# A change to a kernel

A Trainium2 kernel in Tile. Each change is traced through the code before it is run; then its result is given, and at the end why.

## The inputs

From the reference program:

~~~python
kernel_name = 'mk_seq_preln_d1_jaxref_r8_71c02e'
~~~

The reference program's inputs, by name, type and shape:

~~~text
L0_attn_x: float32 [2, 1024, 256]
L0_attn_q_kernel: float32 [256, 256]
L0_attn_k_kernel: float32 [256, 64]
L0_attn_v_kernel: float32 [256, 64]
L0_attn_out_kernel: float32 [256, 256]
L0_ffn_gate_w: float32 [60, 256]
L0_ffn_shared_gate_w: float32 [1, 256]
L0_ffn_w13: float32 [60, 352, 256]
L0_ffn_w2: float32 [60, 256, 176]
L0_ffn_se_gate_up_w: float32 [1408, 256]
L0_ffn_se_down_w: float32 [256, 704]
~~~

## The kernel

This version passes the check below. Parts that the changes do not touch are left out, as marked.

~~~python
from contextlib import ExitStack
import concourse.bass as bass
import concourse.tile as tile
from concourse import mybir
from concourse.masks import make_identity
from concourse._compat import with_exitstack
F32 = mybir.dt.float32
BF16 = mybir.dt.bfloat16
I32 = mybir.dt.int32
AF = mybir.ActivationFunctionType
ALU = mybir.AluOpType
AX = mybir.AxisListType
PSUM = bass.MemoryType.PSUM
P = 128
B, T, C = 2, 1024, 256
NT = B * T // P
TPB = T // P
NH, NKV, H = 16, 4, 16
G = NH // NKV
CC = C // P
QB = 512
NQ = T // QB
E, I = 60, 176
ISH = 704
NC2 = -(-ISH // P)
TOPK = 4
IB = I - P
W1C = 2 * P + 64 + IB
LN_EPS = 1e-5
RMS_EPS = 1e-6
FB = 512
RB = 4
SE = 8
CAPS = [208] * (SE + 6) + [176] * 10 + [160] * 8 + [144] * 6 + [128] * 22
CAP = max(CAPS)
SP = CAP // 2
ES = NT * P
OB = -(-(ES - min(CAPS)) // P)
SLT, TOK = C, C + TOPK
XA = 4
XR = C + 16
NEWTON = 3
LEAD = 2**18
NONE = 1e6
# ... lines 45 to 59 left out
):
# ... lines 61 to 63 left out
    def pool(name, bufs, side="left", space=None):
        kw = {"side": side} if space is None else {"space": space}
        s = ExitStack()
        return s.enter_context(tc.tile_pool(name=name, bufs=bufs, reuse_waits="tile", **kw)), s
    const = ctx.enter_context(tc.tile_pool(name="const", bufs=1, side="left"))
    small = ctx.enter_context(tc.tile_pool(name="small", bufs=4, side="left"))
    wpool = ctx.enter_context(tc.tile_pool(name="wpool", bufs=SE, side="left"))
    acc = const.tile([P, NT, C], F32, name="acc")
    ident = const.tile([P, P], F32, name="ident")
    wgate_sb = const.tile([P, CC, E + 1], F32, name="wgate_sb")
    dram = ctx.enter_context(tc.tile_pool(name="dram", bufs=1, space=bass.MemoryType.DRAM))
    xg = dram.tile([E * ES + 2 * P, XR], F32, name="xg")
    yt = dram.tile([TOPK * NT * P, C], F32, name="yt")
    def row_stats(src, mv, i):
        st = small.tile([P, nc.vector.BN_STATS_DIM], F32, tag="st", name=f"st{i}")
        nc.vector.bn_stats(st, src)
        nc.vector.bn_aggr(mv, st)
    def rsqrt_of(dst, var, eps, n):
        rows = eps if isinstance(eps, tuple) else (eps,)
        dims = [P, n] if len(rows) == 1 else [P, len(rows), n]
        v = small.tile(dims, F32, tag=f"rs_v{len(rows)}", name="rs_v")
        y = small.tile(dims, F32, tag=f"rs_y{len(rows)}", name="rs_y")
        t = small.tile(dims, F32, tag=f"rs_t{len(rows)}", name="rs_t")
        if len(rows) == 1:
            nc.vector.tensor_scalar_add(v, var, eps)
        else:
            for k, f in enumerate(rows):
                nc.vector.tensor_scalar_add(v[:, k, :], var[:, k, :], f)
        nc.vector.tensor_scalar(
            y.bitcast(I32), v.bitcast(I32), -0.5, 1597463007.0, ALU.mult, ALU.add
        )
        for k in range(NEWTON):
            nc.vector.tensor_mul(t, y, y)
            nc.vector.scalar_tensor_tensor(t, t, -0.5, v, ALU.mult, ALU.mult)
            nc.vector.scalar_tensor_tensor(
                dst if k == NEWTON - 1 else y, t, 1.5, y, ALU.add, ALU.mult
            )
    for a, b in ((0, 2), (2, 4), (4, 8), (8, NT)):
        nc.sync.dma_start(acc[:, a:b, :], xt[:, a:b, :])
    make_identity(nc, ident)
    ends_of, ends_s = pool("ends", 1, "right")
    att, att_s = pool("att", 1, "right")
    pj, pj_s = pool("pj", 2, "right")
    wqkv_sb = pj.tile([P, CC, NH * H + 2 * NKV * H], F32, name="wqkv_sb", bufs=1)
    nc.scalar.dma_start(wqkv_sb, wqkv.rearrange("(c p) n -> p c n", p=P))
    rope_sb = pj.tile([P, TPB, 2 * H], F32, name="rope_sb", bufs=1)
    nc.scalar.dma_start(rope_sb, rope)
    odd_sb = const.tile([P, 1], I32, name="odd_sb")
    nc.sync.dma_start(odd_sb, odd)
    wout_sb = ends_of.tile([P, G // 2, C], F32, name="wout_sb")
    nc.sync.dma_start(wout_sb, wout)
    nc.sync.dma_start(wgate_sb, wgate.rearrange("(c p) n -> p c n", p=P))
    tri_sb = const.tile([P, P], F32, name="tri_sb")
    nc.sync.dma_start(tri_sb, tri)
    qpad = [pj.tile([P, G, NKV, 32], F32, name=f"qpad{i}", bufs=1) for i in range(2)]
    kpad = [pj.tile([P, RB, NKV, 32], F32, name=f"kpad{i}", bufs=1) for i in range(2)]
    vaug = att.tile([P, NT, NKV, 3 * H], F32, name="vaug")
    for t in (kpad[0], qpad[0], qpad[1]):
        nc.gpsimd.memset(t, 0.0)
    nc.gpsimd.memset(vaug[:, :, :, H : 2 * H], 1.0)
    nc.gpsimd.memset(kpad[1], 0.0)
    void = pj.tile([SP, 2, XR], F32, name="void", bufs=1)
    nc.gpsimd.memset(void, 0.0)
    nc.gpsimd.memset(void[:, :, TOK : TOK + 1], NONE)
    for e in range(E):
        rows = xg[e * ES : e * ES + CAP, :].rearrange("(t p) c -> p t c", p=SP)
        nc.sync.dma_start(rows, void)
    ws = []
    for e in range(SE):
        ws.append(wpool.tile([P, CC * W1C + 2 * C], F32, tag="w", name=f"w{e}"))
        nc.sync.dma_start(ws[e], wexp[e])
    zero = pj.tile([P, 2, C], F32, name="zero", bufs=1)
    nc.gpsimd.memset(zero, 0.0)
    for i in range(TOPK * NT // 2):
        rows = yt[2 * i * P : 2 * (i + 1) * P, :].rearrange("(t p) c -> p t c", p=P)
        nc.sync.dma_start(rows, zero)
    base = const.tile([P, E], F32, name="base")
    slotid = const.tile([P, E, 2], F32, name="slotid")
    keyrow = const.tile([P, E], F32, name="keyrow")
    keycol = const.tile([E, 1], F32, name="keycol")
    down = const.tile([E, E], F32, name="down")
    expno = const.tile([E, P], F32, name="expno")
    slot1 = const.tile([P, 1], F32, name="slot1")
    rowno = const.tile([P, OB], F32, name="rowno")
    kplace = const.tile([P, TOPK], F32, name="kplace")
    tokno = const.tile([P, NT], F32, name="tokno")
    for t, pattern, first, by_row in (
        (base, [[ES, E]], 1, 0),
        (keyrow[:, 0:SE], [[-1, SE]], SE, 0),
# ... lines 153 to 158 left out
        (rowno, [[P, OB]], 0, 1),
        (kplace, [[NT * P, TOPK]], 0, 0),
        (tokno, [[P, NT]], 0, 1),
    ):
        nc.gpsimd.iota(
            t,
            pattern,
            base=first,
            channel_multiplier=by_row,
            allow_small_or_imprecise_dtypes=True,
        )
    for t in (keyrow[:, 0:SE], keycol[0:SE, :]):
        nc.gpsimd.tensor_scalar(t, t, LEAD, LEAD, ALU.mult, ALU.add)
    tri_b = const.tile([P, P], BF16, name="tri_b")
    nc.gpsimd.tensor_copy(tri_b, tri_sb)
    ones_b = const.tile([P, P], BF16, name="ones_b")
    nc.gpsimd.memset(ones_b, 1.0)
    ones_f = const.tile([E, P], F32, name="ones_f")
    nc.gpsimd.memset(ones_f, 1.0)
    pad = const.tile([P, RB, 8 - TOPK], F32, name="pad")
    for f in range(8 - TOPK):
        nc.gpsimd.memset(pad[:, :, f : f + 1], -1.0 - f)
    took = const.tile([P, NT, E], BF16, name="took")
    before = const.tile([P, NT + 1, E], BF16, name="before")
    nc.gpsimd.memset(before[:, 0, :], 0.0)
    mv2 = const.tile([P, NT, 2], F32, name="mv2")
    rstd2 = const.tile([P, NT], F32, name="rstd2")
    sg = const.tile([P, NT], F32, name="sg")
    wk = const.tile([P, NT, TOPK], F32, name="wk")
    cnt = const.tile([P, E], F32, name="cnt")
    nblk = const.tile([1, E + 1], I32, name="nblk")
    over = const.tile([P, E], F32, name="over")
    cap0 = const.tile([1, E], I32, name="cap0")
    start = const.tile([P, E], F32, name="start")
    byrank = const.tile([1, E], I32, name="byrank")
    mv = const.tile([P, NT, 2], F32, name="mv")
    rstd = const.tile([P, NT], F32, name="rstd")
    ss = const.tile([P, 2, NT], F32, name="ss")
    rqk = const.tile([P, 2, NT], F32, name="rqk")
    qk0, qk0_s = pool("qk0", 1, "left")
    qT = [(qk0, att)[b].tile([P, G, T], F32, name=f"qT{b}") for b in range(B)]
    kT = [(qk0, att)[b].tile([P, T], F32, name=f"kT{b}") for b in range(B)]
# ... lines 201 to 203 left out
    def bank(n, name):
        return ps_misc.tile([P, n], F32, tag="misc", name=name)
    def any_bank(n, name):
        return ps_sc.tile([P, 2 * QB], F32, tag="sc", name=name)[:, 0:n]
    def project(tiles, bank, first):
        copy = nc.scalar.copy if first else nc.vector.tensor_copy
        of = slice(tiles[0], tiles[-1] + 1)
        set_ = tiles[0] // RB
        b, c0 = tiles[0] // TPB, tiles[0] % TPB * P
        hh = H // 2
        turns = ((0, hh, H), (hh, 0, H + hh))
        for k, i in enumerate(tiles):
            row_stats(acc[:, i, :], mv[:, i, :], i)
            if k % 2 and not first:
                yield
        rsqrt_of(rstd[:, of], mv[:, of, 1], LN_EPS, RB)
        if not first:
            yield
        xn, xnT = {}, {}
        for k, i in enumerate(tiles):
            xn[i] = pj.tile([P, C], F32, tag="xn", bufs=RB, name=f"xn{i}")
            nc.vector.tensor_scalar(
                xn[i], acc[:, i, :], mv[:, i, 0:1], rstd[:, i : i + 1], ALU.subtract, ALU.mult
            )
        yield
        for k in range(0, RB, 2):
            tp = bank(2 * CC * P, f"xtp{tiles[k]}").rearrange("p (t c n) -> p t c n", t=2, c=CC)
            for t in range(2):
                for c in range(CC):
                    nc.tensor.transpose(
                        tp[:, t, c, :], xn[tiles[k + t]][:, c * P : (c + 1) * P], ident
                    )
            both = pj.tile([P, 2, CC, P], F32, tag="xnT", name=f"xnT{tiles[k]}")
            copy(both, tp)
            for t in range(2):
                xnT[tiles[k + t]] = both[:, t]
            yield
        rope_of = rope_sb[:, tiles[0] % TPB : tiles[0] % TPB + RB, :]
        u = pj.tile([P, RB, G + 1, NKV, H], F32, tag="u", name=f"u{set_}")
        t2 = pj.tile([P, RB, NH, H], F32, tag="t2", name=f"t2_{set_}")
        def heads(k):
            return u[:, k, 0:G].rearrange("p j g h -> p (j g) h")
        def cos(k, n):
            return rope_of[:, k, None, 0:H].to_broadcast([P, n, H])
        def turn(k):
            q1 = pj.tile([P, NH, H], F32, tag="q1", name=f"q1_{tiles[k]}")
            nc.vector.tensor_tensor(q1, heads(k), cos(k, NH), ALU.mult)
            nc.vector.tensor_add(t2[:, k], q1, t2[:, k])
        for k, i in enumerate(tiles):
            pq = bank(384, f"pq{i}")
            for c in range(CC):
                nc.tensor.matmul(
                    pq, lhsT=xnT[i][:, c, :], rhs=wqkv_sb[:, c, :], start=c == 0, stop=c == CC - 1
                )
            nc.vector.tensor_copy(u[:, k].rearrange("p j g h -> p (j g h)"), pq[:, 0:320])
            nc.vector.tensor_copy(
                vaug[:, i].rearrange("p g (w h) -> p g w h", w=3)[:, :, 0:3:2, :],
                pq[:, 320:384]
                .rearrange("p (g w h) -> p g w h", g=NKV, w=1)
                .to_broadcast([P, NKV, 2, H]),
            )
            for s, (part, f) in enumerate(
                ((u[:, k, 0:G], 1.0 / (NH * H)), (u[:, k, G], 0.25))
            ):
                sq = pj.tile([P, G, NKV, H], F32, tag="sq", bufs=1, name=f"sq{i}_{s}")
                sq = sq if s == 0 else sq[:, 0]
                if first:
                    nc.scalar.activation(
                        sq, part, AF.Square, scale=f**0.5, accum_out=ss[:, s, i : i + 1]
                    )
                else:
                    nc.vector.scalar_tensor_tensor(
                        sq, part, f, part, ALU.mult, ALU.mult, accum_out=ss[:, s, i : i + 1]
                    )
            for to, fr, s0 in turns:
                nc.gpsimd.tensor_tensor(
                    t2[:, k, :, to : to + hh],
                    heads(k)[:, :, fr : fr + hh],
                    rope_of[:, k, None, s0 : s0 + hh].to_broadcast([P, NH, hh]),
                    ALU.mult,
                )
            if first and k:
                turn(k - 1)
            yield
        k1 = pj.tile([P, RB, NKV, H], F32, tag="k1", bufs=1, name=f"k1_{set_}")
        k2 = pj.tile([P, RB, NKV, H], F32, tag="k2", bufs=1, name=f"k2_{set_}")
        nc.vector.tensor_tensor(
            k1, u[:, :, G], rope_of[:, :, None, 0:H].to_broadcast([P, RB, NKV, H]), ALU.mult
        )
        for to, fr, s0 in turns:
            nc.vector.tensor_tensor(
                k2[:, :, :, to : to + hh],
                u[:, :, G, :, fr : fr + hh],
                rope_of[:, :, None, s0 : s0 + hh].to_broadcast([P, RB, NKV, hh]),
                ALU.mult,
            )
        nc.vector.tensor_add(kpad[set_ % 2][:, :, :, 0:H], k1, k2)
        if first:
            turn(RB - 1)
        tp = bank(RB * P, f"ktp{set_}").rearrange("p (t n) -> p t n", t=RB)
        for k in range(RB):
            nc.tensor.transpose(
                tp[:, k, :], kpad[set_ % 2][:, k].rearrange("p g h -> p (g h)"), ident
            )
        copy(kT[b][:, c0 : c0 + RB * P], tp.rearrange("p t n -> p (t n)"))
        rsqrt_of(rqk[:, :, of], ss[:, :, of], (RMS_EPS, H * RMS_EPS), RB)
        yield
        def queries(k):
            i = tiles[k]
            rq = rqk[:, 0, i : i + 1]
            to = qpad[i % 2][:, :, :, 0:H].rearrange("p j g h -> p (j g) h")
            if first:
                nc.vector.tensor_scalar_mul(to, t2[:, k], rq)
                return
            q1 = pj.tile([P, NH, H], F32, tag="q1", name=f"q1_{i}")
            nc.vector.scalar_tensor_tensor(q1, heads(k), rq, cos(k, NH), ALU.mult, ALU.mult)
            nc.vector.scalar_tensor_tensor(to, t2[:, k], rq, q1, ALU.mult, ALU.add)
        queries(0)
        if not first:
            yield
        for k, i in enumerate(tiles):
            tp = bank(G * P, f"qtp{i}").rearrange("p (j n) -> p j n", j=G)
            for j in range(G):
                nc.tensor.transpose(
                    tp[:, j, :], qpad[i % 2][:, j].rearrange("p g h -> p (g h)"), ident
                )
            copy(qT[b][:, :, c0 + k * P : c0 + (k + 1) * P], tp)
            if k + 1 < RB:
                queries(k + 1)
                yield
    def scores(b, qb, jp, jj, s):
        t0, s0, j = qb * QB, s * P, 2 * jp + jj
        scs = []
        for half in range(2):
            sc = ps_sc.tile([P, 2, QB], F32, tag="sc", name="sc")
            scs.append(sc)
            for gg in range(2):
                r = 32 * (2 * half + gg)
                nc.tensor.matmul(
                    sc[:, gg, :],
                    lhsT=kT[b][r : r + 32, s0 : s0 + P],
                    rhs=qT[b][r : r + 32, j, t0 : t0 + QB],
                    start=True,
                    stop=True,
                )
        es = []
        i = b * TPB + s
        for sc in scs:
            ex = att.tile([P, 2, QB], F32, tag="ex", bufs=4, name="ex")
            nc.scalar.activation(ex, sc, AF.Exp, scale=rqk[:, 1, i : i + 1])
            es.append(ex)
        return es
    SWAP = [(m + H) % 32 for m in range(32)]
    slow = []
    later = []
    num = den = None
    def group_end(av, encT, jp, jj):
        nonlocal num, den
        if jj == 0:
            num = ends_of.tile([P, QB], F32, tag="num", bufs=2, name="num")
            den = ends_of.tile([P, QB], F32, tag="den", bufs=2, name="den")
            nc.vector.tensor_copy(num, av)
            slow.append(lambda d=den, n=num: nc.vector.stream_shuffle(d, n, SWAP))
            return
        while slow:
            slow.pop(0)()
        n, d = num, den
        den2 = ends_of.tile([P, QB], F32, tag="den2", bufs=1, name="den2")
        nc.vector.copy_predicated(n, odd_sb.to_broadcast([P, QB]), av)
        nc.vector.stream_shuffle(den2, av, SWAP)
        slow.append(lambda: nc.vector.copy_predicated(d, odd_sb.to_broadcast([P, QB]), den2))
        for c in range(0, QB, P):
            slow.append(lambda c=c: nc.vector.reciprocal(d[:, c : c + P], d[:, c : c + P]))
        slow.append(lambda: nc.vector.tensor_mul(encT[:, jp, :], n, d))
    def out_step(i, t, encT):
        def step():
            po = bank(2 * C, f"po{i}").rearrange("p (t c) -> p t c", t=2)
            for k in range(2):
                for jp in range(G // 2):
                    nc.tensor.matmul(
                        po[:, k, :],
                        lhsT=encT[:, jp, (t + k) * P : (t + k + 1) * P],
                        rhs=wout_sb[:, jp, :],
                        start=jp == 0,
                        stop=jp == G // 2 - 1,
                    )
            nc.vector.tensor_add(acc[:, i : i + 2, :], po, acc[:, i : i + 2, :])
        return step
    scatters = []
    def route(n, tiles, gap, copy, paced):
        nt = len(tiles)
        of_n = slice(tiles[0], tiles[-1] + 1)
        def rtile(tag, width):
            return rw.tile([P, RB, width], F32, tag=tag, name=f"{tag}{n}")[:, 0:nt, :]
        for k, i in enumerate(tiles):
            row_stats(acc[:, i, :], mv2[:, i, :], i)
            if k % 2:
                yield
        rsqrt_of(rstd2[:, of_n], mv2[:, of_n, 1], LN_EPS, nt)
        yield
        for i in tiles:
            nc.vector.tensor_scalar(
                xs[:, i, 0:C],
                acc[:, i, :],
                mv2[:, i, 0:1],
                rstd2[:, i : i + 1],
                ALU.subtract,
                ALU.mult,
            )
        nc.gpsimd.tensor_copy(xs[:, of_n, TOK], tokno[:, of_n])
        yield
        lg = rtile("lg", E + 1)
        for k in range(0, nt, 2):
            tp = bank(2 * CC * P, f"tp2_{tiles[k]}").rearrange("p (c t n) -> p c t n", c=CC, t=2)
            for t in range(2):
                for c in range(CC):
                    nc.tensor.transpose(
                        tp[:, c, t, :], xs[:, tiles[k + t], c * P : (c + 1) * P], ident
                    )
            copy(
                x2T[:, :, tiles[k] * P : (tiles[k] + 2) * P],
                tp.rearrange("p c t n -> p c (t n)"),
            )
            yield
        lp = bank(nt * 64, f"lg{n}").rearrange("p (t e) -> p t e", t=nt)
        for t, i in enumerate(tiles):
            for c in range(CC):
                nc.tensor.matmul(
                    lp[:, t, 0 : E + 1],
                    lhsT=x2T[:, c, i * P : (i + 1) * P],
# ... lines 434 to 438 left out
        nmx = small.tile([P, RB], F32, tag="nmx", name=f"nmx{n}")[:, 0:nt]
        nc.vector.tensor_reduce(nmx, lg[:, :, 0:E], AX.X, ALU.max)
        ex = rtile("rex", E)
        nc.vector.tensor_tensor(
            ex, lg[:, :, 0:E], nmx[:, :, None].to_broadcast([P, nt, E]), ALU.subtract
        )
        nc.scalar.activation(ex, ex, AF.Exp)
        nc.scalar.activation(sg[:, of_n], lg[:, :, E], AF.Exp, scale=-1.0)
        nc.vector.tensor_scalar_add(sg[:, of_n], sg[:, of_n], 1.0)
        nc.vector.reciprocal(sg[:, of_n], sg[:, of_n])
        yield
        sm = small.tile([P, RB], F32, tag="sm", name=f"sm{n}")[:, 0:nt]
# ... lines 451 to 471 left out
        for _ in range(gap):
# ... lines 473 to 496 left out
        def send(t, k, n):
            i = tiles[t]
            at_ = const.tile([P, n], I32, name=f"idx{i}_{k}")
# ... lines 500 to 521 left out
        def weigh(t, i):
            hit = rw.tile([P, E], F32, tag="hit", name=f"hit{n}")
            for k in range(TOPK):
                nc.vector.scalar_tensor_tensor(
                    hit,
                    slot[:, t, :],
                    at[:, t, k : k + 1],
                    cw[:, t, :],
                    ALU.is_equal,
                    ALU.mult,
                    accum_out=wk[:, i, k : k + 1],
                )
# ... lines 534 to 536 left out
    def count(bank):
# ... lines 538 to 553 left out
        ahead_of = rk.tile([E, E], F32, name="ahead_of")
        nc.vector.tensor_scalar(ahead_of, keyrow[0:E, :], keycol, 1.0, ALU.is_lt, ALU.mult)
        behind_it = rk.tile([E, 1], F32, name="behind_it")
        nc.vector.tensor_reduce(behind_it, ahead_of, AX.X, ALU.add)
        has = rk.tile([E, E], F32, name="has")
        nc.vector.tensor_scalar(has, down, behind_it, 1.0, ALU.is_equal, ALU.mult)
        key["ahead_of"], key["has"] = ahead_of, has
    def ranks(bank):
# ... lines 562 to 576 left out
        rank = rk.tile([P, E], F32, name="rank")
        nc.vector.tensor_copy(rank, who[:, E : 2 * E])
        caps = rk.tile([P, E], F32, name="caps")
        nc.vector.memset(caps, float(min(CAPS)))
        for r in range(1, E):
            if CAPS[r] < CAPS[r - 1]:
                step = rk.tile([P, E], F32, name=f"step{r}")
# ... lines 584 to 590 left out
        more = rk.tile([1, E, OB], F32, name="more_b")
# ... lines 592 to 597 left out
        blks = rk.tile([1, E + 1], F32, name="blks")
# ... lines 599 to 602 left out
    def shared(blocks, sw, ps_sg, ps_so):
        def ups(n, hs):
            for m in range(NC2):
                last = m == NC2 - 1
                ps = []
                for part in range(1 if last else 2):
                    p = ps_sg.tile([P, FB], F32, tag=f"sg{part}", name=f"sg{n}_{m}_{part}")
# ... lines 610 to 627 left out
        def downs(n, hs):
            for t in range(FB // P):
                i = n * (FB // P) + t
                po = ps_so.tile([P, C], F32, tag="so", name=f"so{i}")
# ... lines 632 to 646 left out
        for n in blocks:
            hs = sw.tile([P, NC2, FB], F32, tag="hs", name=f"hs{n}")
# ... lines 649 to 654 left out
    def up(xT, w, h, n, ps_gu, name):
        ab = ps_gu.tile([P, 2, P * 2], F32, tag="gua", name=f"gua{name}")
        ps = {"ga": ab[:, 0, :], "ua": ab[:, 1, :]}
        ps["gub"] = ps_gu.tile([P, P * 2], F32, tag="gub", name=f"gub{name}")
        for part, c0, m in (("ga", 0, P), ("ua", P, P), ("gub", 2 * P, 64 + IB)):
# ... lines 660 to 672 left out
    def send_back(y, at):
        s = nc.gpsimd.indirect_dma_start(
            out=yt[:, :],
            out_offset=bass.IndirectOffsetOnAxis(ap=at, axis=0),
            in_=y,
            in_offset=None,
            bounds_check=TOPK * NT * P - 1,
            oob_is_err=False,
        )
        if scattered:
            tc.declare_no_dep(s.ins, group="back", reason="rows of their own")
        tc.add_to_no_dep_group("back", s.ins)
        scattered.append(s)
    def place(dst, rows, me):
        n = rows.shape[0]
        k0 = small.tile([n, 1], F32, tag="k0", name="k0")
        hit = small.tile([n, TOPK], F32, tag="wh", name="wh")
        nc.vector.scalar_tensor_tensor(
            hit, rows[:, SLT : SLT + TOPK], me, kplace[0:n, :], ALU.is_equal, ALU.mult,
            accum_out=k0,
        )
        nc.vector.tensor_add(dst, k0, rows[:, TOK : TOK + 1])
    order = [
        (b, qb, jp, jj, s)
# ... lines 697 to 699 left out
        for jj in range(2)
        for s in range(TPB)
    ]
    with tc.manual_schedule(engines={mybir.EngineType.PE}), ExitStack() as both:
# ... lines 704 to 707 left out
        )
        def warm(n):
            to = bank(P, "warm")
            for _ in range(n):
                nc.tensor.matmul(to, lhsT=ident, rhs=ident, start=True, stop=True)
        warm(24)
        early = project(range(RB), any_bank, True)
        late = project(range(RB, TPB), bank, False)
        for _ in range(3):
            next(early)
        for _ in range(2):
            next(late)
        for _ in range(RB):
            next(early)
        warm(8)
        next(early)
        warm(12)
        for _ in early:
            pass
        R = len(order)
        RQ = R // (B * NQ)
        behind = [(0, late)]
        for k in (2, 3):
            behind.append((0, project(range(k * RB, (k + 1) * RB), bank, False)))
        ends = []
        def fill(r):
            if ends and ends[0][0] <= r:
                ends.pop(0)[1]()
                return
            while behind and behind[0][0] <= r:
                try:
                    next(behind[0][1])
                    return
                except StopIteration:
                    behind.pop(0)
        encT = av = None
        ahead = scores(*order[0])
        for _ in range(2):
            next(late)
        for r, (b, qb, jp, jj, s) in enumerate(order):
            if r == R // B:
                for _, steps in behind:
                    assert next(steps, R) == R
                behind.clear()
                pj_s.close()
                qk0_s.close()
                fc, fc_s = pool("fc", 1, "left")
                xs = fc.tile([P, NT, XR], F32, name="xs")
                nc.gpsimd.memset(xs[:, :, C:XR], 0.0)
                x2T = fc.tile([P, CC, NT * P], F32, name="x2T")
                ws1_sb = fc.tile([P, CC, 2 * ISH], F32, name="ws1_sb")
                nc.sync.dma_start(ws1_sb, ws1.rearrange("(c p) n -> p c n", p=P))
                ws2_sb = fc.tile([P, NC2, C], F32, name="ws2_sb")
                nc.sync.dma_start(ws2_sb, ws2.rearrange("(c p) n -> p c n", p=P))
                rw, rw_s = pool("rw", 2, "left")
                for n in range(B * NQ - 1):
                    tiles = range(n * RB, (n + 1) * RB)
                    behind.append(
                        ((n + 1) * RQ + 8, route(n, tiles, 3, nc.vector.tensor_copy, True))
# ... lines 767 to 770 left out
            fill(r)
            if jp == 0 and jj == 0 and s == 0:
                encT = ends_of.tile(
                    [P, G // 2, QB], F32, tag="encT", bufs=1, name=f"encT{b}_{qb}"
                )
            if s == 0:
                av = ps_av.tile([P, QB], F32, tag="av", name=f"av{b}_{qb}_{jp}_{jj}")
            for g in range(NKV):
                nc.tensor.matmul(
                    av[32 * g : 32 * g + 32, :],
                    lhsT=vaug[:, b * TPB + s, g, H * jj : H * jj + 32],
                    rhs=es[g // 2][:, g % 2, :],
                    start=s == 0,
                    stop=s == TPB - 1,
                )
            for _ in range((1, 1, 2)[r] if r < 3 else 0):
                fill(r)
            if s == TPB - 1:
                group_end(av, encT, jp, jj)
                if jp == 1 and jj == 1:
                    for t in range(0, QB // P, 2):
                        i = (b * T + qb * QB) // P + t
                        ends.append((r + (9 if r + 1 < R else 5), out_step(i, t, encT)))
            elif slow:
                slow.pop(0)()
            if later:
# ... lines 797 to 805 left out
        ps_m2, ps_m2_s = pool("ps_m2", 1, space=PSUM)
        turns = [0]
        def bank(n, name):
            turns[0] += 1
            of = (ps_misc, ps_m2)[turns[0] % 2]
            return of.tile([P, n], F32, tag="misc", name=name)
        sw, sw_s = pool("sw", 2, "left")
        ps_sg, ps_sg_s = pool("ps_sg", 2, space=PSUM)
        ps_so, ps_so_s = pool("ps_so", 2, space=PSUM)
        h = RB // 2
        rest = [
            route(NT // RB - 1 + k, range(NT - RB + k * h, NT - RB + (k + 1) * h), 3, nc.scalar.copy, False)
            for k in range(2)
        ]
        for _, steps in behind:
            for _ in steps:
                pass
        blocks = range(NT * P // FB)
        half = len(blocks) // 2
        went = 0
        for r, _ in enumerate(shared(blocks[:half], sw, ps_sg, ps_so)):
            for _ in range(2 if r >= 3 else 1):
                if ends:
                    fill(R + r)
                elif r >= 5:
                    next(rest[went % 2], None)
                    went += 1
# ... lines 833 to 841 left out
        hbuf = [eh.tile([P, 2, CAP], F32, name=f"hbuf{i}") for i in range(3)]
# ... lines 843 to 849 left out
        def tile_of(cap):
            return (cap // 2, 2) if cap > P else (cap, 1)
        def rows_of(r, no):
            rows, n = tile_of(CAPS[r])
            xe = ew.tile([P, 2, XR], F32, tag="xe", bufs=XA + 3, name=f"xe{r}")[0:rows, 0:n, :]
            nc.sync.dma_start(
                xe, xg[bass.ds(no * ES, CAPS[r]), :].rearrange("(t p) c -> p t c", p=rows)
            )
            return xe
        def weights_of(no, r):
            w = wpool.tile([P, CC * W1C + 2 * C], F32, tag="w", name=f"w{r}")
            nc.sync.dma_start(w, wexp[bass.ds(no, 1)].rearrange("o p c -> p (o c)"))
            return w
        def expert_at(r):
            if r < SE:
                return r
            return nc.values_load(
                byrank[0:1, r : r + 1],
                engines=(mybir.EngineType.SP,),
                min_val=0,
                max_val=E - 1,
            )
        def turned(r, xe):
            rows, n = tile_of(CAPS[r])
            tp = ps_x.tile([P, CC, CAP], F32, tag="tpe", name=f"tpe{r}")[:, :, 0 : CAPS[r]]
# ... lines 875 to 881 left out
            xT = ew.tile([P, CC, CAP], F32, tag="xT", name=f"xT{r}")[:, :, 0 : CAPS[r]]
            nc.vector.tensor_copy(xT, tp)
            return xT
        def second(r, w, h, xe):
            rows, n = tile_of(CAPS[r])
            dst = ew.tile([P, 2], I32, tag="dst", name=f"dst{r}")[0:rows, :]
            for t in range(n):
                place(dst[:, t : t + 1], xe[:, t, :], slotid[0:rows, r, t : t + 1])
            po = ps_y.tile([P, 2, C], F32, tag="ye", name=f"ye{r}")[0:rows, 0:n, :]
            ys = ew.tile([P, 2, C], F32, tag="ys", name=f"ys{r}")[0:rows, 0:n, :]
# ... lines 892 to 912 left out
        ):
            def spare(n, name):
                return ps_x.tile([P, 2 * CAP], F32, tag="tpe", name=name)[:, 0:n]
            nos = {}
            xes = {}
            def bring(k):
                r = turn_of[k]
                if r not in nos:
                    nos[r] = expert_at(r)
                ws.append(weights_of(nos[r], r))
# ... lines 923 to 948 left out
    def over_block(e, j, c0, w):
        r0 = nc.snap(e * ES + c0 + j * P)
        xo = ew.tile([P, XR], F32, tag="xo", bufs=1, name="xo")
        nc.sync.dma_start(xo, xg[bass.ds(r0, P), :])
        ok = small.tile([P, 1], I32, tag="ok", name="ok")
        nc.vector.tensor_tensor(ok, rowno[:, bass.ds(j, 1)], over[:, bass.ds(e, 1)], ALU.is_lt)
        xz = ew.tile([P, XR], F32, tag="xz", bufs=1, name="xz")
# ... lines 956 to 958 left out
        me = small.tile([P, 1], F32, tag="me", name="me")
        nc.vector.tensor_add(me, rowno[:, bass.ds(j, 1)], start[:, bass.ds(e, 1)])
        dst = ew.tile([P, 1], I32, tag="dst", name="dst_o")
        place(dst, xz, me)
        tp = ps_x.tile([P, CC, P], F32, tag="tpe", name="tpe_o")
        for c in range(CC):
            nc.tensor.transpose(tp[:, c, :], xz[:, c * P : (c + 1) * P], ident)
        xT = ew.tile([P, CC, P], F32, tag="xT", name="xT_o")
# ... lines 967 to 969 left out
        po = ps_y.tile([P, C], F32, tag="ye", name="ye_o")
# ... lines 971 to 978 left out
        ys = ew.tile([P, C], F32, tag="ys", name="ys_o")
# ... lines 980 to 982 left out
    with tc.If(most > 0):
        with tc.For_i(0, E) as e:
            n_e = nc.values_load(nblk[0:1, bass.ds(e, 1)], min_val=0, max_val=OB)
            with tc.If(n_e > 0):
                w = wpool.tile([P, CC * W1C + 2 * C], F32, tag="w", name="w_o")
# ... lines 988 to 999 left out
    def gather(i):
        got = gw.tile([P, TOPK, C], F32, tag="got", name=f"got{i}")
        rows = yt.rearrange("(k n p) c -> n p k c", k=TOPK, p=P)
        nc.sync.dma_start(got, rows[i])
        for k in range(TOPK):
            nc.vector.scalar_tensor_tensor(
                acc[:, i, :], got[:, k, :], wk[:, i, k : k + 1], acc[:, i, :], ALU.mult, ALU.add
            )
    with tc.manual_schedule(engines={mybir.EngineType.PE, mybir.EngineType.DVE}):
        todo = list(range(NT))
        for r, _ in enumerate(shared(blocks[half:], sw, ps_sg, ps_so)):
# ... lines 1011 to 1063 left out
def kernel(**inputs):
# ... lines 1065 to 1069 left out
    for name, a in _laid_out(inputs).items():
        a = np.ascontiguousarray(a)
        arrays[f"in_{name}_dram"] = a
        args.append(
            nc.dram_tensor(
# ... lines 1075 to 1077 left out
    args.append(nc.dram_tensor("out_0_dram", (B, T, C), F32, kind="ExternalOutput").ap())
# ... lines 1079 to 1083 left out
~~~

## The check

Each version is built for the chip and then run in the instruction-level simulator with its race detector on. The run must end, and the outputs must be finite and agree with the reference within bounds. A version can fail by a data race, a semaphore race, a deadlock, NaN or inf, wrong values, a read of memory that it has not written, or a refusal by the build. The simulator fills memory that was never written with NaN and refuses most reads of bytes that still belong to an earlier tile. Tile gives a tile its slot at its first write; tiles of one tag take their slots in the order in which the code first writes them, while other ready work may be reordered; a deadlock over slots is found when the kernel is built.

## Change 1, to the kernel above

~~~diff
--- before.py
+++ after.py
@@ -78,17 +78,11 @@
         st = small.tile([P, nc.vector.BN_STATS_DIM], F32, tag="st", name=f"st{i}")
         nc.vector.bn_stats(st, src)
         nc.vector.bn_aggr(mv, st)
-    def rsqrt_of(dst, var, eps, n):
-        rows = eps if isinstance(eps, tuple) else (eps,)
-        dims = [P, n] if len(rows) == 1 else [P, len(rows), n]
-        v = small.tile(dims, F32, tag=f"rs_v{len(rows)}", name="rs_v")
-        y = small.tile(dims, F32, tag=f"rs_y{len(rows)}", name="rs_y")
-        t = small.tile(dims, F32, tag=f"rs_t{len(rows)}", name="rs_t")
-        if len(rows) == 1:
-            nc.vector.tensor_scalar_add(v, var, eps)
-        else:
-            for k, f in enumerate(rows):
-                nc.vector.tensor_scalar_add(v[:, k, :], var[:, k, :], f)
+    def rsqrt_of(dst, v):
+        dims = list(v.shape)
+        kind = "".join(str(n) for n in dims[1:])
+        y = small.tile(dims, F32, tag=f"rs_y{kind}", name="rs_y")
+        t = small.tile(dims, F32, tag=f"rs_t{kind}", name="rs_t")
         nc.vector.tensor_scalar(
             y.bitcast(I32), v.bitcast(I32), -0.5, 1597463007.0, ALU.mult, ALU.add
         )
@@ -192,6 +186,7 @@
     start = const.tile([P, E], F32, name="start")
     byrank = const.tile([1, E], I32, name="byrank")
     mv = const.tile([P, NT, 2], F32, name="mv")
+    var = const.tile([P, NT], F32, name="var")
     rstd = const.tile([P, NT], F32, name="rstd")
     ss = const.tile([P, 2, NT], F32, name="ss")
     rqk = const.tile([P, 2, NT], F32, name="rqk")
@@ -212,20 +207,18 @@
         b, c0 = tiles[0] // TPB, tiles[0] % TPB * P
         hh = H // 2
         turns = ((0, hh, H), (hh, 0, H + hh))
+        rope_of = rope_sb[:, tiles[0] % TPB : tiles[0] % TPB + RB, :]
+        xn, xnT = {}, {}
         for k, i in enumerate(tiles):
             row_stats(acc[:, i, :], mv[:, i, :], i)
-            if k % 2 and not first:
+            xn[i] = pj.tile([P, C], F32, tag="xn", bufs=RB + 2, name=f"xn{i}")
+            nc.vector.tensor_scalar_sub(xn[i], acc[:, i, :], mv[:, i, 0:1])
+            if set_ == 1 or k % 2 and not first:
                 yield
-        rsqrt_of(rstd[:, of], mv[:, of, 1], LN_EPS, RB)
-        if not first:
-            yield
-        xn, xnT = {}, {}
-        for k, i in enumerate(tiles):
-            xn[i] = pj.tile([P, C], F32, tag="xn", bufs=RB, name=f"xn{i}")
-            nc.vector.tensor_scalar(
-                xn[i], acc[:, i, :], mv[:, i, 0:1], rstd[:, i : i + 1], ALU.subtract, ALU.mult
-            )
-        yield
+        nc.vector.tensor_scalar_add(var[:, of], mv[:, of, 1], LN_EPS)
+        rsqrt_of(rstd[:, of], var[:, of])
+        if set_ != 1:
+            yield
         for k in range(0, RB, 2):
             tp = bank(2 * CC * P, f"xtp{tiles[k]}").rearrange("p (t c n) -> p t c n", t=2, c=CC)
             for t in range(2):
@@ -237,83 +230,164 @@
             copy(both, tp)
             for t in range(2):
                 xnT[tiles[k + t]] = both[:, t]
-            yield
-        rope_of = rope_sb[:, tiles[0] % TPB : tiles[0] % TPB + RB, :]
-        u = pj.tile([P, RB, G + 1, NKV, H], F32, tag="u", name=f"u{set_}")
+            if first and k == 0:
+                yield
+            elif not first:
+                yield
+        def norm(*which):
+            v = small.tile([P, 2, RB], F32, tag="ms", name=f"ms{set_}_{which[0]}")
+            for s in which:
+                nc.vector.scalar_tensor_tensor(
+                    v[:, s], var[:, of], (RMS_EPS, H * RMS_EPS)[s], ss[:, s, of], ALU.mult, ALU.add
+                )
+            a, b_ = which[0], which[-1] + 1
+            rsqrt_of(rqk[:, a:b_, of], v[:, a:b_])
+        pk = bank(RB * 2 * NKV * H, f"pk{set_}").rearrange("p (t w n) -> p t w n", t=RB, w=2)
+        pqs = {}
+        def project_to(to, i, c0, n):
+            for c in range(CC):
+                nc.tensor.matmul(
+                    to,
+                    lhsT=xnT[i][:, c, :],
+                    rhs=wqkv_sb[:, c, c0 : c0 + n],
+                    start=c == 0,
+                    stop=c == CC - 1,
+                )
+        def queries_of(k):
+            pqs[k] = bank(2 * NH * H, f"pq{tiles[k]}").rearrange("p (t n) -> p t n", t=2)
+            for t in range(2):
+                project_to(pqs[k][:, t], tiles[k + t], 0, NH * H)
+        for k, i in enumerate(tiles):
+            project_to(pk[:, k].rearrange("p w n -> p (w n)"), i, NH * H, 2 * NKV * H)
+        if first:
+            for k in range(0, RB, 2):
+                queries_of(k)
+        uk = pj.tile([P, RB, NKV, H], F32, tag="uk", bufs=1, name=f"uk{set_}")
+        k1 = pj.tile([P, RB, NKV, H], F32, tag="k1", bufs=1, name=f"k1_{set_}")
+        k2 = pj.tile([P, RB, NKV, H], F32, tag="k2", bufs=1, name=f"k2_{set_}")
+        nc.vector.tensor_copy(uk.rearrange("p t g h -> p t (g h)"), pk[:, :, 0, :])
+        def square_keys():
+            sq = pj.tile([P, RB, NKV * H], F32, tag="sqk", bufs=1, name=f"sqk{set_}")
+            of_k = uk.rearrange("p t g h -> p t (g h)")
+            nc.vector.scalar_tensor_tensor(sq, of_k, 1.0 / NKV, of_k, ALU.mult, ALU.mult)
+            nc.vector.tensor_reduce(ss[:, 1, of], sq, AX.X, ALU.add)
+        def turn_keys():
+            nc.vector.tensor_tensor(
+                k1, uk, rope_of[:, :, None, 0:H].to_broadcast([P, RB, NKV, H]), ALU.mult
+            )
+            for to, fr, s0 in turns:
+                nc.vector.tensor_tensor(
+                    k2[:, :, :, to : to + hh],
+                    uk[:, :, :, fr : fr + hh],
+                    rope_of[:, :, None, s0 : s0 + hh].to_broadcast([P, RB, NKV, hh]),
+                    ALU.mult,
+                )
+            nc.vector.tensor_add(kpad[set_ % 2][:, :, :, 0:H], k1, k2)
+        def values():
+            for k, i in enumerate(tiles):
+                to = vaug[:, i].rearrange("p g (w h) -> p g w h", w=3)[:, :, 0:3:2, :]
+                fr = (
+                    pk[:, k, 1]
+                    .rearrange("p (g w h) -> p g w h", g=NKV, w=1)
+                    .to_broadcast([P, NKV, 2, H])
+                )
+                if first:
+                    nc.scalar.activation(to, fr, AF.Copy, scale=rstd[:, i : i + 1])
+                else:
+                    nc.vector.tensor_scalar_mul(to, fr, rstd[:, i : i + 1])
+        def keys():
+            tp = bank(RB * P, f"ktp{set_}").rearrange("p (t n) -> p t n", t=RB)
+            for k in range(RB):
+                nc.tensor.transpose(
+                    tp[:, k, :], kpad[set_ % 2][:, k].rearrange("p g h -> p (g h)"), ident
+                )
+            copy(kT[b][:, c0 : c0 + RB * P], tp.rearrange("p t n -> p (t n)"))
+        if first:
+            square_keys()
+            turn_keys()
+        elif b == 0:
+            turn_keys()
+            values()
+            yield
+            keys()
+            square_keys()
+            yield
+            norm(1)
+            yield
+        else:
+            square_keys()
+            values()
+            yield
+            norm(1)
+            yield
+            nc.vector.tensor_tensor(
+                uk.rearrange("p t g h -> p t (g h)"),
+                uk.rearrange("p t g h -> p t (g h)"),
+                rqk[:, 1, of, None].to_broadcast([P, RB, NKV * H]),
+                ALU.mult,
+            )
+            turn_keys()
+            yield
+            keys()
+            yield
+        u = pj.tile([P, RB, G, NKV, H], F32, tag="u", name=f"u{set_}")
         t2 = pj.tile([P, RB, NH, H], F32, tag="t2", name=f"t2_{set_}")
         def heads(k):
-            return u[:, k, 0:G].rearrange("p j g h -> p (j g) h")
+            return u[:, k].rearrange("p j g h -> p (j g) h")
         def cos(k, n):
             return rope_of[:, k, None, 0:H].to_broadcast([P, n, H])
+        def take(k):
+            copy(
+                u[:, k : k + 2].rearrange("p t j g h -> p t (j g h)"),
+                pqs[k],
+            )
+            for i in (k, k + 1):
+                sq = pj.tile([P, G, NKV, H], F32, tag="sq", bufs=1, name=f"sq{tiles[i]}")
+                ms = ss[:, 0, tiles[i] : tiles[i] + 1]
+                f = 1.0 / (NH * H)
+                if first:
+                    nc.scalar.activation(sq, u[:, i], AF.Square, scale=f**0.5, accum_out=ms)
+                else:
+                    nc.vector.scalar_tensor_tensor(
+                        sq, u[:, i], f, u[:, i], ALU.mult, ALU.mult, accum_out=ms
+                    )
+                for to, fr, s0 in turns:
+                    nc.gpsimd.tensor_tensor(
+                        t2[:, i, :, to : to + hh],
+                        heads(i)[:, :, fr : fr + hh],
+                        rope_of[:, i, None, s0 : s0 + hh].to_broadcast([P, NH, hh]),
+                        ALU.mult,
+                    )
         def turn(k):
             q1 = pj.tile([P, NH, H], F32, tag="q1", name=f"q1_{tiles[k]}")
             nc.vector.tensor_tensor(q1, heads(k), cos(k, NH), ALU.mult)
             nc.vector.tensor_add(t2[:, k], q1, t2[:, k])
-        for k, i in enumerate(tiles):
-            pq = bank(384, f"pq{i}")
-            for c in range(CC):
-                nc.tensor.matmul(
-                    pq, lhsT=xnT[i][:, c, :], rhs=wqkv_sb[:, c, :], start=c == 0, stop=c == CC - 1
-                )
-            nc.vector.tensor_copy(u[:, k].rearrange("p j g h -> p (j g h)"), pq[:, 0:320])
-            nc.vector.tensor_copy(
-                vaug[:, i].rearrange("p g (w h) -> p g w h", w=3)[:, :, 0:3:2, :],
-                pq[:, 320:384]
-                .rearrange("p (g w h) -> p g w h", g=NKV, w=1)
-                .to_broadcast([P, NKV, 2, H]),
-            )
-            for s, (part, f) in enumerate(
-                ((u[:, k, 0:G], 1.0 / (NH * H)), (u[:, k, G], 0.25))
-            ):
-                sq = pj.tile([P, G, NKV, H], F32, tag="sq", bufs=1, name=f"sq{i}_{s}")
-                sq = sq if s == 0 else sq[:, 0]
-                if first:
-                    nc.scalar.activation(
-                        sq, part, AF.Square, scale=f**0.5, accum_out=ss[:, s, i : i + 1]
-                    )
-                else:
-                    nc.vector.scalar_tensor_tensor(
-                        sq, part, f, part, ALU.mult, ALU.mult, accum_out=ss[:, s, i : i + 1]
-                    )
-            for to, fr, s0 in turns:
-                nc.gpsimd.tensor_tensor(
-                    t2[:, k, :, to : to + hh],
-                    heads(k)[:, :, fr : fr + hh],
-                    rope_of[:, k, None, s0 : s0 + hh].to_broadcast([P, NH, hh]),
-                    ALU.mult,
-                )
-            if first and k:
-                turn(k - 1)
-            yield
-        k1 = pj.tile([P, RB, NKV, H], F32, tag="k1", bufs=1, name=f"k1_{set_}")
-        k2 = pj.tile([P, RB, NKV, H], F32, tag="k2", bufs=1, name=f"k2_{set_}")
-        nc.vector.tensor_tensor(
-            k1, u[:, :, G], rope_of[:, :, None, 0:H].to_broadcast([P, RB, NKV, H]), ALU.mult
-        )
-        for to, fr, s0 in turns:
-            nc.vector.tensor_tensor(
-                k2[:, :, :, to : to + hh],
-                u[:, :, G, :, fr : fr + hh],
-                rope_of[:, :, None, s0 : s0 + hh].to_broadcast([P, RB, NKV, hh]),
-                ALU.mult,
-            )
-        nc.vector.tensor_add(kpad[set_ % 2][:, :, :, 0:H], k1, k2)
         if first:
-            turn(RB - 1)
-        tp = bank(RB * P, f"ktp{set_}").rearrange("p (t n) -> p t n", t=RB)
-        for k in range(RB):
-            nc.tensor.transpose(
-                tp[:, k, :], kpad[set_ % 2][:, k].rearrange("p g h -> p (g h)"), ident
-            )
-        copy(kT[b][:, c0 : c0 + RB * P], tp.rearrange("p t n -> p (t n)"))
-        rsqrt_of(rqk[:, :, of], ss[:, :, of], (RMS_EPS, H * RMS_EPS), RB)
-        yield
+            for k in range(0, RB, 2):
+                take(k)
+            keys()
+            values()
+            yield
+            turn(0)
+            turn(1)
+            norm(0, 1)
+        else:
+            for k in range(0, RB, 2):
+                queries_of(k)
+                take(k)
+                yield
+            norm(0)
+            yield
         def queries(k):
             i = tiles[k]
             rq = rqk[:, 0, i : i + 1]
             to = qpad[i % 2][:, :, :, 0:H].rearrange("p j g h -> p (j g) h")
+            if first and k < 2:
+                nc.vector.tensor_scalar_mul(to, t2[:, k], rq)
+                return
             if first:
-                nc.vector.tensor_scalar_mul(to, t2[:, k], rq)
+                turn(k)
+                nc.scalar.activation(to, t2[:, k], AF.Copy, scale=rq)
                 return
             q1 = pj.tile([P, NH, H], F32, tag="q1", name=f"q1_{i}")
             nc.vector.scalar_tensor_tensor(q1, heads(k), rq, cos(k, NH), ALU.mult, ALU.mult)
@@ -327,8 +401,10 @@
                 nc.tensor.transpose(
                     tp[:, j, :], qpad[i % 2][:, j].rearrange("p g h -> p (g h)"), ident
                 )
+            if first and k + 1 < RB:
+                queries(k + 1)
             copy(qT[b][:, :, c0 + k * P : c0 + (k + 1) * P], tp)
-            if k + 1 < RB:
+            if not first and k + 1 < RB:
                 queries(k + 1)
                 yield
     def scores(b, qb, jp, jj, s):
@@ -350,7 +426,7 @@
         i = b * TPB + s
         for sc in scs:
             ex = att.tile([P, 2, QB], F32, tag="ex", bufs=4, name="ex")
-            nc.scalar.activation(ex, sc, AF.Exp, scale=rqk[:, 1, i : i + 1])
+            nc.scalar.activation(ex, sc, AF.Exp, scale=rqk[:, 1, i : i + 1] if b == 0 else 1.0)
             es.append(ex)
         return es
     SWAP = [(m + H) % 32 for m in range(32)]
@@ -399,7 +475,9 @@
             row_stats(acc[:, i, :], mv2[:, i, :], i)
             if k % 2:
                 yield
-        rsqrt_of(rstd2[:, of_n], mv2[:, of_n, 1], LN_EPS, nt)
+        v = small.tile([P, nt], F32, tag="var2", name=f"var2_{n}")
+        nc.vector.tensor_scalar_add(v, mv2[:, of_n, 1], LN_EPS)
+        rsqrt_of(rstd2[:, of_n], v)
         yield
         for i in tiles:
             nc.vector.tensor_scalar(
@@ -710,17 +788,14 @@
             to = bank(P, "warm")
             for _ in range(n):
                 nc.tensor.matmul(to, lhsT=ident, rhs=ident, start=True, stop=True)
-        warm(24)
+        warm(11)
         early = project(range(RB), any_bank, True)
         late = project(range(RB, TPB), bank, False)
-        for _ in range(3):
-            next(early)
-        for _ in range(2):
-            next(late)
-        for _ in range(RB):
-            next(early)
-        warm(8)
         next(early)
+        next(early)
+        warm(7)
+        next(early)
+        next(late)
         warm(12)
         for _ in early:
             pass
@@ -742,7 +817,7 @@
                     behind.pop(0)
         encT = av = None
         ahead = scores(*order[0])
-        for _ in range(2):
+        for _ in range(RB - 1):
             next(late)
         for r, (b, qb, jp, jj, s) in enumerate(order):
             if r == R // B:
@@ -768,7 +843,8 @@
             es = ahead
             if r + 1 < R:
                 ahead = scores(*order[r + 1])
-            fill(r)
+            if r != 2:
+                fill(r)
             if jp == 0 and jj == 0 and s == 0:
                 encT = ends_of.tile(
                     [P, G // 2, QB], F32, tag="encT", bufs=1, name=f"encT{b}_{qb}"
@@ -783,7 +859,7 @@
                     start=s == 0,
                     stop=s == TPB - 1,
                 )
-            for _ in range((1, 1, 2)[r] if r < 3 else 0):
+            if r in (0, 2):
                 fill(r)
             if s == TPB - 1:
                 group_end(av, encT, jp, jj)
~~~

### Trace

1. Hunks in order.
- `rsqrt_of(dst, v)`: takes a finished variance; tags become `rs_y{kind}` and `rs_t{kind}` in `small`.
- New const tile `var` [P, NT].
- `project`, first part: `xn` is only centred, `bufs=RB + 2`, and the yields move.
- `project`, middle: `norm`, `pk` and `pqs` banks, `uk`, `k1`, `k2`, `sqk`; keys, values and queries are separated, with one path each for `first`, `b == 0` and `b == 1`.
- `queries` for `first`: a mix of VectorE and ScalarE, issued before the `qT` copy.
- `scores`: the Exp scale is `rqk[:, 1, i]` for b == 0, else 1.0.
- `route`: new `var2` tile.
- Driver: `warm` counts, the `next(early)` and `next(late)` counts, `range(RB - 1)`, `if r != 2: fill(r)`, `if r in (0, 2): fill(r)`.

2. Does the arithmetic survive without rstd in `xn`? Let q' = q/rstd and var = 1/rstd². `norm` forms ss' + eps·var, which is (ss + eps)/rstd², so q'·rsqrt of it equals q·rsqrt(ss + eps). For keys, 1/NKV = 0.25 and H·RMS_EPS match the old factors. `values` multiplies by `rstd[:, i : i + 1]`. For b == 1, `square_keys` reads `uk` before the in-place product with `rqk[:, 1, of, None]`, and `scores` then uses 1.0. The algebra closes.

3. Shapes. `pk` holds 4·2·4·16 = 512 fp32, one 2 KiB bank. `pqs[k]` holds 2·256 = 512. `project_to(..., NH * H, 2 * NKV * H)` reads weight columns 256:384, keys then values, as the old 256:320 and 320:384 did. In `take`, `i` is local (k, k+1) for `u`, `t2` and `rope_of`, while `ss` uses `tiles[i]`. For `norm(1)`, `v[:, 1:2]` is [P, 1, 4], as is `rqk[:, 1:2, of]`. These agree.

4. Accumulation groups in one bank: `project_to` runs both values of c for one tile before the next tile starts. The Trainium skill's PSUM page says a first matmul clears the bank's bits but not its data; completed groups therefore keep their sums. Closed by the nesting of `for c in range(CC)` inside each call.

5. Could slots lock? The late path takes `pk` from `misc`, and its readers (`uk` copy, `values`) stand before the next yield, ahead of `keys`' bank. `queries_of(k)` and `take(k)` share one step. In the first path, `values()` stands after `keys()`, with `pk` still live when `ktp` wants a slot. The `u` copies release `pqs` without any later PE work, and `values` needs only `pk` and `rstd`. The number of `sc` slots is left out, so the sum is not formed, but no cycle appears.

6. First trips of `early`: call 1 runs statistics for tiles 0..3 and yields after `rsqrt_of`; call 2 does `xtp0`; call 3 does `xtp2`, `pk`, both query banks, keys and values; the final loop does `turn(0)`, `turn(1)`, `norm(0, 1)` and all queries. `ss[:, 0]` comes from the Square accumulators and `ss[:, 1]` from `square_keys`, both before `norm(0, 1)`. So `rqk[:, :, 0:4]` is written before `scores(*order[0])`. `queries(2)` and `queries(3)` call `turn(k)` before the ScalarE copy. This part closes.

7. Is `late` far enough along when `scores` reaches tiles 4..7? Here `set_ == 1` and b == 0. Steps by call:
- 1 to 4: statistics and `xn` of tiles 4, 5, 6, 7, since `set_ == 1` yields on every k.
- 5: `var`, `rstd`, `xtp4` (no yield after `rsqrt_of`).
- 6: `xtp6`.
- 7: `pk`, `uk`, `turn_keys`, `values`.
- 8: `keys()`, `square_keys()`.
- 9: `norm(1)`, the only writer of `rqk[:, 1, 4:8]`.
- 10, 11: query banks; 12: `norm(0)`; 13 onward: queries.

8. Calls made. The prologue has one `next(late)`. After `ahead = scores(*order[0])`, `range(RB - 1)` gives three: total 4. `ends` is empty in these trips, so each `fill` advances `late`.
- r = 0: `scores(order[1])`, fill gives 5, the fill in the middle gives 6.
- r = 1: `scores(order[2])`, fill gives 7, no second fill.
- r = 2: `scores(order[3])`, the first fill is skipped, the middle fill gives 8.
- r = 3: `ahead = scores(*order[r + 1])` is s = 4, b = 0, and only after it comes `fill(r)`, call 9.

9. What does `scores(order[4])` read? `kT[0][.., 512:640]` was written by call 8, so the matmuls are good. The Exp takes `scale=rqk[:, 1, i : i + 1] if b == 0 else 1.0` with i = 4. `norm(1)` for `of` = 4:8 is traced after it. Could the scheduler save this? No: in code order the read stands before the write, so dependency tracking makes the write wait for the read.

10. Cross-check against the old counts: 2 + 2 before the loop, then 2, 2 and 3 fills make 11, and the old eleventh step ended with `rsqrt_of(rqk[:, :, of], ...)`. The old schedule reached the norm exactly by the end of r = 2. The new one stops one step short, at 8 of 9. The lines left out before `fill(r)` are the closing bracket and the `es`/`ahead` lines which the diff's context shows, so no extra call hides there.

11. What lies in `rqk[:, 1, 4]`? `rqk` is a const tile, bufs=1, allocated at the start from a pool that stays open; set 0 wrote columns 0:4 only. Columns 4:8 of row 1 have never been written by anyone and belong to no earlier tile, so they hold the simulator's NaN. The activation computes exp(score·NaN) = NaN into `ex`, and the `av` matmuls carry it to `num` and `den`. The access stays in bounds and the later write is ordered, so it is no race.

12. Remaining places: `vaug` of tiles 4..7 is written at call 7, before its use at r = 4. For qb = 1, r + 1 = 32 comes long after call 17. For b == 1 the generators are drained, or asserted drained, at `R // B`. `var2` has its own tag and is written before `rsqrt_of`. None of these adds a fault.

13. Ranking: the build has no refusal in the printed lines and no slot cycle. The premature read of `rqk[:, 1, 4]` is certain on every schedule. It should surface as NaN from the Exp; a report worded as an unwritten read is the near alternative. Forecast: failure by NaN.

Verdict before the run: it produces NaN or inf (chance of passing: 4 in 100).

### Result

The version read memory that it had not written, or went out of bounds.

~~~text
RuntimeError: Attempt to read data for sbuf tensor rqk_273 (id: 59) accessed memory that's uninitialized
~~~

## Trying a fix

Steps 8 to 11 found this fault. The message's `rqk_273` is the const tile `rqk`; its 273 and id 59 only label it. The unwritten bytes are `rqk[:, 1, 4]`, since `late` has made 8 of its 9 required calls. `range(RB - 1)` must supply one more.

~~~diff
--- before.py
+++ after.py
@@ -818,5 +818,5 @@
         encT = av = None
         ahead = scores(*order[0])
-        for _ in range(RB - 1):
+        for _ in range(RB):
             next(late)
         for r, (b, qb, jp, jj, s) in enumerate(order):
~~~

Calls of `late` now total 5 before the loop, 7 after r = 0, 8 after r = 1 and 9 after r = 2. Thus `norm(1)` precedes `scores(order[4])`, and `keys()` precedes it too. The extra early call needs one `misc` bank for `xtp4`, freed by a VectorE copy that needs no later PE work. Each later set still finishes before r = 64. The b = 1 path, which the first failure may have hidden, is the main remaining risk. Chance of passing: 88 in 100.

The patched version passed the check.

The run confirms that `late` reaches `norm(1)` before `scores(*order[4])` is traced, and that no second fault showed on the b = 1 path in the simulator; the patched version was not run on a chip. The patch cures the fault. It gives up the count `range(RB - 1)` and moves `late` one call forward from call 5 on. Dropping `if r != 2:` would also supply the ninth call.

## Why change 1 failed

The rule comes from the order of the code and Tile's dependency tracking: a read traced before a write stays before it, so no reordering lets `norm(1)` overtake the Exp. The kernel before the change was protected by its counts: its `rsqrt_of(rqk[:, :, of], ...)` stood in the eleventh call, and exactly eleven had been made by the end of r = 2.

A chip would be harmed (not run): the Exp would scale by whatever bytes SBUF held.

The trace in hindsight. The cause was right, but the outcome named was not: NaN was forecast, and the run stopped on a read of unwritten memory. Steps 7 to 9 decided it, and step 10's old count of eleven holds as well.

Step 13 is false where it says "It should surface as NaN from the Exp". The message refuses the read itself, which step 13 kept only as "the near alternative". Step 11 shares the fault where it says "The activation computes exp(score·NaN) = NaN" and lets the `av` matmuls carry it on: the run stopped at the read, so no NaN was formed from it.

Step 5 left slot pressure partly open because the `sc` slot count is not printed. The failing version reached simulation, so the build found no slot deadlock in it, and the patched version, with one `misc` bank used earlier, passed too.

To carry over. When a change moves yields in a generator that feeds a consumer through counted `next` and `fill` calls, recount which call writes each consumed column and compare it with the calls made before the consumer is traced. A never-written operand can be reported at the read itself, as here, not only as a later NaN.
